# Attention inner loop: four exp slots, a separate bf16 buffer for the softmax row sums, and two key tiles per step

A Trainium2 kernel in raw Bass for eight cores, reviewed for correctness before it was run.

## The reference

~~~python
import numpy as np
import jax
import jax.numpy as jnp
def _softmax(x, axis=-1):
    return jax.nn.softmax(x, axis=axis)
def _gelu(x):
    return jax.nn.gelu(x, approximate=True)
def _silu(x):
    return jax.nn.silu(x)
def _sigmoid(x):
    return jax.nn.sigmoid(x)
def _layernorm(x, axis=-1, eps=1e-5):
    m = jnp.mean(x, axis=axis, keepdims=True)
    v = jnp.var(x, axis=axis, keepdims=True)
    return (x - m) / jnp.sqrt(v + eps)
def _scatter_add(tgt, idx, src, axis=0):
    return tgt.at[idx].add(src)
def _segment_sum(src, seg, n):
    return jax.ops.segment_sum(src, seg, n)
kernel_name = 'mk_seq_preln_d2_jaxref_1024_c0d6e6'
def setup_inputs(seed: int = 0):
    np.random.seed(seed)
    _w = jnp.asarray
    def _L0_attn_setup():
        import math
        import jax, jax.numpy as jnp
        import numpy as np
        D_MODEL = 1024
        N_HEADS = 16
        D_K = D_MODEL // N_HEADS
        D_C = 256
        B, S = (2, 2048)
        key = jax.random.key(seed)
        ks = jax.random.split(key, 7)
        sd = lambda fan_in: 1.0 / math.sqrt(fan_in)
        return {'x': jax.random.normal(ks[0], (B, S, D_MODEL), dtype=jnp.float32), 'W_dq': jax.random.uniform(ks[1], (D_MODEL, D_C), minval=-sd(D_MODEL), maxval=sd(D_MODEL), dtype=jnp.float32), 'W_uq': jax.random.uniform(ks[2], (D_C, N_HEADS * D_K), minval=-sd(D_C), maxval=sd(D_C), dtype=jnp.float32), 'W_dkv': jax.random.uniform(ks[3], (D_MODEL, D_C), minval=-sd(D_MODEL), maxval=sd(D_MODEL), dtype=jnp.float32), 'W_uk': jax.random.uniform(ks[4], (D_C, N_HEADS * D_K), minval=-sd(D_C), maxval=sd(D_C), dtype=jnp.float32), 'W_uv': jax.random.uniform(ks[5], (D_C, N_HEADS * D_K), minval=-sd(D_C), maxval=sd(D_C), dtype=jnp.float32), 'W_o': jax.random.uniform(ks[6], (N_HEADS * D_K, D_MODEL), minval=-sd(N_HEADS * D_K), maxval=sd(N_HEADS * D_K), dtype=jnp.float32)}
    _L0_attn_in = _L0_attn_setup()
    def _L0_ffn_setup():
        import jax, jax.numpy as jnp
        import numpy as np
        THRESHOLD = 0.1
        key = jax.random.key(seed)
        k1, k2, k3 = jax.random.split(key, 3)
        B, S, D, E = (4, 4096, 1024, 8)
        inputs = jax.random.normal(k1, (B, S, D), dtype=jnp.float32)
        gate_w = jax.random.normal(k2, (D, E), dtype=jnp.float32) * 0.02
        gate_b = jnp.zeros((E,), dtype=jnp.float32)
        expert_w = jax.random.normal(k3, (E, D, D), dtype=jnp.float32) * 0.02
        expert_b = jnp.zeros((E, D), dtype=jnp.float32)
        return {'inputs': inputs, 'gate_w': gate_w, 'gate_b': gate_b, 'expert_w': expert_w, 'expert_b': expert_b}
    _L0_ffn_in = _L0_ffn_setup()
    def _L1_attn_setup():
        import jax, jax.numpy as jnp
        import numpy as np
        H = 1024
        NH = 16
        HD = H // NH
        EPS = 1e-05
        def _attn_block(x, ln_gamma, ln_beta, W_qkv, b_qkv, W_out, b_out):
            B, S, _ = x.shape
            mu = jnp.mean(x, axis=-1, keepdims=True)
            var = jnp.mean(jnp.square(x - mu), axis=-1, keepdims=True)
            xn = (x - mu) / jnp.sqrt(var + EPS) * ln_gamma + ln_beta
            qkv = jnp.einsum('bsh,oh->bso', xn, W_qkv) + b_qkv
            qkv = qkv.reshape(B, S, 3, NH, HD).transpose(2, 0, 3, 1, 4)
            q, k, v = (qkv[0], qkv[1], qkv[2])
            scores = jnp.einsum('bhqd,bhkd->bhqk', q, k) / jnp.sqrt(jnp.asarray(HD, x.dtype))
            probs = jax.nn.softmax(scores, axis=-1)
            ctx = jnp.einsum('bhqk,bhkd->bhqd', probs, v)
            ctx = ctx.transpose(0, 2, 1, 3).reshape(B, S, H)
            out = jnp.einsum('bsh,oh->bso', ctx, W_out) + b_out
            return x + out
        key = jax.random.key(seed)
        ks = jax.random.split(key, 5)
        b_qkv = float(np.sqrt(6.0 / (H + 3 * H)))
        b_out = float(np.sqrt(6.0 / (H + H)))
        return {'hidden_states': jax.random.normal(ks[0], (2, 2048, H), dtype=jnp.float32), 'ln_gamma': jnp.ones((H,), jnp.float32), 'ln_beta': jnp.zeros((H,), jnp.float32), 'W_qkv': jax.random.uniform(ks[1], (3 * H, H), jnp.float32, -b_qkv, b_qkv), 'b_qkv': jnp.zeros((3 * H,), jnp.float32), 'W_out': jax.random.uniform(ks[2], (H, H), jnp.float32, -b_out, b_out), 'b_out': jnp.zeros((H,), jnp.float32)}
    _L1_attn_in = _L1_attn_setup()
    def _L1_ffn_setup():
        import jax, jax.numpy as jnp
        import numpy as np
        B, S, D = (8, 8192, 1024)
        H, GS, K = (16, 16, 64)
        HD = D // H
        DH4 = D // 4
        key = jax.random.key(seed)
        ks = jax.random.split(key, 8)
        def w(k, shape):
            fan_in = shape[0]
            return jax.random.normal(k, shape, dtype=jnp.float32) / np.sqrt(fan_in).astype(np.float32)
        return {'hidden_states': jax.random.normal(ks[0], (B, S, D), dtype=jnp.float32), 'Wq': w(ks[1], (D, D)), 'Wk': w(ks[2], (D, D)), 'Wv': w(ks[3], (D, D)), 'Wo': w(ks[4], (D, D)), 'Ws1': w(ks[5], (D, DH4)), 'bs1': jnp.zeros((DH4,), dtype=jnp.float32), 'Ws2': w(ks[6], (DH4, 1)), 'bs2': jnp.zeros((1,), dtype=jnp.float32)}
    _L1_ffn_in = _L1_ffn_setup()
    _d = {
        "L0_attn_x": _L0_attn_in["x"],
        "L0_attn_W_dq": _L0_attn_in["W_dq"],
        "L0_attn_W_uq": _L0_attn_in["W_uq"],
        "L0_attn_W_dkv": _L0_attn_in["W_dkv"],
        "L0_attn_W_uk": _L0_attn_in["W_uk"],
        "L0_attn_W_uv": _L0_attn_in["W_uv"],
        "L0_attn_W_o": _L0_attn_in["W_o"],
        "L0_ffn_gate_w": _L0_ffn_in["gate_w"],
        "L0_ffn_gate_b": _L0_ffn_in["gate_b"],
        "L0_ffn_expert_w": _L0_ffn_in["expert_w"],
        "L0_ffn_expert_b": _L0_ffn_in["expert_b"],
        "L1_attn_ln_gamma": _L1_attn_in["ln_gamma"],
        "L1_attn_ln_beta": _L1_attn_in["ln_beta"],
        "L1_attn_W_qkv": _L1_attn_in["W_qkv"],
        "L1_attn_b_qkv": _L1_attn_in["b_qkv"],
        "L1_attn_W_out": _L1_attn_in["W_out"],
        "L1_attn_b_out": _L1_attn_in["b_out"],
        "L1_ffn_Wq": _L1_ffn_in["Wq"],
        "L1_ffn_Wk": _L1_ffn_in["Wk"],
        "L1_ffn_Wv": _L1_ffn_in["Wv"],
        "L1_ffn_Wo": _L1_ffn_in["Wo"],
        "L1_ffn_Ws1": _L1_ffn_in["Ws1"],
        "L1_ffn_bs1": _L1_ffn_in["bs1"],
        "L1_ffn_Ws2": _L1_ffn_in["Ws2"],
        "L1_ffn_bs2": _L1_ffn_in["bs2"],
    }
    _x0 = _d["L0_attn_x"]
    _d["L0_attn_x"] = jax.random.normal(jax.random.fold_in(jax.random.key(seed), 1), (16, 2048, 1024), dtype=_x0.dtype)
    del _x0
    return _d
def reference(L0_attn_x, L0_attn_W_dq, L0_attn_W_uq, L0_attn_W_dkv, L0_attn_W_uk, L0_attn_W_uv, L0_attn_W_o, L0_ffn_gate_w, L0_ffn_gate_b, L0_ffn_expert_w, L0_ffn_expert_b, L1_attn_ln_gamma, L1_attn_ln_beta, L1_attn_W_qkv, L1_attn_b_qkv, L1_attn_W_out, L1_attn_b_out, L1_ffn_Wq, L1_ffn_Wk, L1_ffn_Wv, L1_ffn_Wo, L1_ffn_Ws1, L1_ffn_bs1, L1_ffn_Ws2, L1_ffn_bs2):
    def _L0_attn_ref(x, W_dq, W_uq, W_dkv, W_uk, W_uv, W_o):
        import math
        import jax, jax.numpy as jnp
        import numpy as np
        D_MODEL = 1024
        N_HEADS = 16
        D_K = D_MODEL // N_HEADS
        D_C = 256
        B, S = (2, 2048)
        Bx, Sx, _ = x.shape
        c_q = x @ W_dq
        Q = (c_q @ W_uq).reshape(Bx, Sx, N_HEADS, D_K)
        c_kv = x @ W_dkv
        K = (c_kv @ W_uk).reshape(Bx, Sx, N_HEADS, D_K)
        V = (c_kv @ W_uv).reshape(Bx, Sx, N_HEADS, D_K)
        scores = jnp.einsum('bqhd,bkhd->bhqk', Q, K) / math.sqrt(D_K)
        causal = jnp.tril(jnp.ones((Sx, Sx), dtype=bool))
        scores = jnp.where(causal, scores, -jnp.inf)
        attn = jax.nn.softmax(scores, axis=-1)
        out = jnp.einsum('bhqk,bkhd->bqhd', attn, V).reshape(Bx, Sx, N_HEADS * D_K)
        return out @ W_o
    def _L0_ffn_ref(inputs, gate_w, gate_b, expert_w, expert_b):
        import jax, jax.numpy as jnp
        import numpy as np
        THRESHOLD = 0.1
        d = inputs.shape[-1]
        x = inputs.reshape(-1, d)
        gate_logits = jax.nn.softmax(x @ gate_w + gate_b, axis=-1)
        selected = (gate_logits >= THRESHOLD).astype(x.dtype)
        weights = gate_logits * selected
        wsum = jnp.sum(weights, axis=-1, keepdims=True)
        weights = weights / jnp.where(wsum == 0, jnp.ones_like(wsum), wsum)
        E = expert_w.shape[0]
        out = jnp.zeros((x.shape[0], expert_w.shape[-1]), dtype=x.dtype)
        for e in range(E):
            out = out + weights[:, e:e + 1] * (x @ expert_w[e] + expert_b[e])
        return out.reshape(*inputs.shape[:-1], out.shape[-1])
    def _L1_attn_ref(hidden_states, ln_gamma, ln_beta, W_qkv, b_qkv, W_out, b_out):
        import jax, jax.numpy as jnp
        import numpy as np
        H = 1024
        NH = 16
        HD = H // NH
        EPS = 1e-05
        def _attn_block(x, ln_gamma, ln_beta, W_qkv, b_qkv, W_out, b_out):
            B, S, _ = x.shape
            mu = jnp.mean(x, axis=-1, keepdims=True)
            var = jnp.mean(jnp.square(x - mu), axis=-1, keepdims=True)
            xn = (x - mu) / jnp.sqrt(var + EPS) * ln_gamma + ln_beta
            qkv = jnp.einsum('bsh,oh->bso', xn, W_qkv) + b_qkv
            qkv = qkv.reshape(B, S, 3, NH, HD).transpose(2, 0, 3, 1, 4)
            q, k, v = (qkv[0], qkv[1], qkv[2])
            scores = jnp.einsum('bhqd,bhkd->bhqk', q, k) / jnp.sqrt(jnp.asarray(HD, x.dtype))
            probs = jax.nn.softmax(scores, axis=-1)
            ctx = jnp.einsum('bhqk,bhkd->bhqd', probs, v)
            ctx = ctx.transpose(0, 2, 1, 3).reshape(B, S, H)
            out = jnp.einsum('bsh,oh->bso', ctx, W_out) + b_out
            return x + out
        return _attn_block(hidden_states, ln_gamma, ln_beta, W_qkv, b_qkv, W_out, b_out)
    def _L1_ffn_ref(hidden_states, Wq, Wk, Wv, Wo, Ws1, bs1, Ws2, bs2):
        import jax, jax.numpy as jnp
        import numpy as np
        B, S, D = (8, 8192, 1024)
        H, GS, K = (16, 16, 64)
        HD = D // H
        DH4 = D // 4
        b, s, d = hidden_states.shape
        n_total_groups = s // GS
        groups = hidden_states.reshape(b, n_total_groups, GS, d).mean(axis=2)
        h = jax.nn.relu(jnp.einsum('bgd,df->bgf', groups, Ws1) + bs1)
        scores = (jnp.einsum('bgf,fo->bgo', h, Ws2) + bs2)[..., 0]
        probs = jax.nn.softmax(scores, axis=-1)
        _, top_idx = jax.lax.top_k(probs, K)
        sel = jnp.take_along_axis(groups, top_idx[:, :, None], axis=1)
        Q = jnp.einsum('bkd,de->bke', sel, Wq).reshape(b, K, H, HD).transpose(0, 2, 1, 3)
        Kt = jnp.einsum('bkd,de->bke', sel, Wk).reshape(b, K, H, HD).transpose(0, 2, 1, 3)
        V = jnp.einsum('bkd,de->bke', sel, Wv).reshape(b, K, H, HD).transpose(0, 2, 1, 3)
        attn = jax.nn.softmax(jnp.einsum('bhqd,bhkd->bhqk', Q, Kt) / np.sqrt(HD).astype(np.float32), axis=-1)
        ctx = jnp.einsum('bhqk,bhkd->bhqd', attn, V)
        out_g = jnp.einsum('bkd,de->bke', ctx.transpose(0, 2, 1, 3).reshape(b, K, d), Wo)
        pos = top_idx[:, :, None] * GS + jnp.arange(GS)
        vals = jnp.broadcast_to(out_g[:, :, None, :], (b, K, GS, d))
        out = jnp.zeros((b, s, d), dtype=hidden_states.dtype)
        out = out.at[jnp.arange(b)[:, None, None], pos].set(vals)
        return out
    x = L0_attn_x
    x = x + _L0_attn_ref(_layernorm(x, axis=-1), L0_attn_W_dq, L0_attn_W_uq, L0_attn_W_dkv, L0_attn_W_uk, L0_attn_W_uv, L0_attn_W_o)
    x = x + _L0_ffn_ref(_layernorm(x, axis=-1), L0_ffn_gate_w, L0_ffn_gate_b, L0_ffn_expert_w, L0_ffn_expert_b)
    x = x + _L1_attn_ref(_layernorm(x, axis=-1), L1_attn_ln_gamma, L1_attn_ln_beta, L1_attn_W_qkv, L1_attn_b_qkv, L1_attn_W_out, L1_attn_b_out)
    x = x + _L1_ffn_ref(_layernorm(x, axis=-1), L1_ffn_Wq, L1_ffn_Wk, L1_ffn_Wv, L1_ffn_Wo, L1_ffn_Ws1, L1_ffn_bs1, L1_ffn_Ws2, L1_ffn_bs2)
    return x
~~~

## The kernel before

This version passed the check below.

Parts that the change does not touch are left out, as marked.

~~~python
import math
from collections import defaultdict
import numpy as np
import concourse.bass as bass
import concourse.mybir as mybir
from concourse.bass_utils import run_bass_kernel_spmd
F32 = mybir.dt.float32
BF16 = mybir.dt.bfloat16
AF = mybir.ActivationFunctionType
ALU = mybir.AluOpType
AX = mybir.AxisListType
S = 2048
DM = 1024
NH = 16
HD = 64
DC = 256
NE = 8
GS = 16
NT = S // 128
EPS = 1e-5
NEG = -1.0e30
N_CORES = 8
SEQ_PER_CORE = 2
ENGINES = ("tensor", "scalar", "vector", "gpsimd", "sync")
# ... lines 25 to 42 left out
AUXF_W = 128 + 248 + 128 + 4 + 4
AUXB_W = 576
# ... lines 45 to 85 left out
IN_SHAPES = {
# ... lines 87 to 95 left out
class Prog:
    def __init__(self, nc):
        self.nc = nc
        self.sem = {e: nc.alloc_semaphore("sem_" + e) for e in ENGINES}
# ... lines 100 to 104 left out
    def _waits(self, eng, after):
# ... lines 106 to 118 left out
        for key, val in need.items():
            if self.seen[(eng, key)] < val:
                self.seen[(eng, key)] = val
                out.append((key, val))
        return out
    def op(self, eng, fn, *after, sig=True):
        waits = self._waits(eng, after)
        tok = None
        if sig:
            self.count[eng] += 1
            tok = (eng, self.count[eng])
        self.items[eng].append((fn, waits, eng if sig else None, 1))
        return tok
    def pe(self, fn, *after, sig=False):
# ... lines 133 to 137 left out
    def dma(self, eng, fn, lane, *after):
        if lane not in self.sem:
            self.sem[lane] = self.nc.alloc_semaphore("dma_" + lane)
            self.lane_engine[lane] = eng
        assert self.lane_engine[lane] == eng, lane
        waits = self._waits(eng, after)
        self.count[lane] += 16
        self.items[eng].append((fn, waits, lane, 16))
        return (lane, self.count[lane])
    def finish(self):
        for lane, eng in self.lane_engine.items():
            self.items[eng].append((None, [(lane, self.count[lane])], None, 0))
    def emit(self):
        with self.nc.Block() as blk:
            for name in ENGINES:
                def section(obj, name=name):
                    for fn, waits, sig, by in self.items[name]:
                        hold = waits
                        last = None
                        if waits and fn is not None and by != 16:
                            hold, last = waits[:-1], waits[-1]
                        for key, val in hold:
                            obj.wait_ge(self.sem[key], val)
                        if fn is None:
                            continue
                        ins = fn(obj)
                        if last is not None:
                            ins.wait_op(self.sem[last[0]], last[1], "sem-ge")
                        if sig is not None:
                            ins.then_inc(self.sem[sig], by)
                getattr(blk, name)(section)
P0, P1, P2, P3, P4, P5, P6, P_END = (0, 16384, 32768, 40960, 53248, 59392,
                                     63488, 67584)
WOUT_SPLIT = 6
class Core:
    def __init__(self, nc, n_seq):
        self.nc = nc
        self.P = Prog(nc)
        a = nc.alloc_sbuf_tensor
        self.xres = a("xres", [128, NT * DM], F32).ap()
        self.pool = a("pool", [128, P_END], BF16).ap()
        self.poolf = self.pool.bitcast(F32)
        self.auxf = a("auxf", [128, AUXF_W], F32).ap()
        self.auxb = a("auxb", [128, AUXB_W], BF16).ap()
        self.bn = a("bn", [128, 4 * 12], F32).ap()
        self.mv = a("mv", [128, NT * 2], F32).ap()
        self.lnv = a("lnv", [128, NT * 2], F32).ap()
        self.rs = a("rs", [128, NT * 2], F32).ap()
        self.hs = a("hs", [128, NT * 2], F32).ap()
        self.cst = a("cst", [128, 8], F32).ap()
        self.vl1 = a("vl1", [128, 32], F32).ap()
        self.bvb = a("bvb", [128, 512], F32).ap()
        self.nrm = a("nrm", [128, 32], F32).ap()
        self.m8 = a("m8", [128, 8], BF16).ap()
        self.at4 = a("at4", [128, 1024], BF16).ap()
        self.zt = a("zt", [128, 32], F32).ap()
        self.negc = a("negc", [128, 2], F32).ap()
        self.gw = a("gw", [128, 128], BF16).ap()
        self.gwf = a("gwf", [128, 64], F32).ap()
        self.gb = a("gb", [128, 8], F32).ap()
        self.gt = a("gt", [128, 96], F32).ap()
        self.w32 = a("w32", [128, 128], F32).ap()
        self.w16 = a("w16", [128, 256], BF16).ap()
        self.ps = nc.alloc_psum_tensor("ps", [128, 4096], F32).ap()
        self.psb = self.ps.bitcast(BF16)
        self.idf = self.auxf[:, 0:128]
        self.auxg = self.auxf[:, 128:376]
        self.tril = self.auxf[:, 376:504]
        self.mask4 = self.auxf[:, 504:508]
        self.mhl = self.auxf[:, 508:512]
        self.idb = self.auxb[:, 0:128]
        self.ones = self.auxb[:, 128:256]
        self.low = self.auxb[:, 256:512]
        self.neg = self.auxb[:, 512:576]
        self.d = {k: nc.dram_tensor(k, v, F32, kind="ExternalInput").ap()
                  for k, v in IN_SHAPES.items()}
        self.x_d = nc.dram_tensor("x", [n_seq, S, DM], F32,
                                  kind="ExternalInput").ap()
        self.brow_d = nc.dram_tensor("brow", [2, DM], BF16).ap()
        self.brow = self.pl(P4 + 2048, DM, 0, 2)
        self.zr_d = nc.dram_tensor("zr", [4, 2, 512], F32).ap()
        self.out_d = nc.dram_tensor("out", [n_seq, S, DM], F32,
                                    kind="ExternalOutput").ap()
        self.n_seq = n_seq
        self.xt = [None] * NT
        self.slot_no = 0
        self.block_no = 0
        self.scale_at = 0
        self.zc_free = self.rz_free = None
        self.zt_free, self.zr_free = {}, {}
        self.sq_free = None
        self.m8_free = None
        self.slot_exp = {}
        self.slot_free = {}
        self.fill_no = 0
        self.fb = (6, 7)
    def slot(self, g):
        k = g % 5
        return self.at4 if k == 4 else self.pl(P5 + k * 1024, 1024)
    def pl(self, off, w, p0=0, p1=128):
        return self.pool[p0:p1, off:off + w]
    def plf(self, off, w, p0=0, p1=128):
        return self.poolf[p0:p1, off // 2:off // 2 + w]
    def bank(self, b, w=512, c0=0, p0=0, p1=128):
        return self.ps[p0:p1, b * 512 + c0:b * 512 + c0 + w]
    def bankb(self, b, w=1024, c0=0):
        return self.psb[:, b * 1024 + c0:b * 1024 + c0 + w]
    def x(self, t, c0=0, w=DM):
        return self.xres[:, t * DM + c0:t * DM + c0 + w]
    def mm(self, out, lhsT, rhs, start, stop, *after, sig=False, pos=None):
        if pos is None:
            return self.P.pe(lambda e: e.matmul(out, lhsT, rhs, start=start,
                                                stop=stop), *after, sig=sig)
        return self.P.pe(lambda e: e.matmul(out, lhsT, rhs, start=start,
                                            stop=stop, tile_position=pos),
                         *after, sig=sig)
    def mm64(self, out, lhsT, rhs, start, stop, *after, sig=False):
        for h in range(2):
            tok = self.mm(out[64 * h:64 * h + 64], lhsT[:, 64 * h:64 * h + 64],
                          rhs, start, stop, *(after if h == 0 else ()),
                          sig=sig and h == 1, pos=(0, 64 * h))
        return tok
    def transp(self, out, src, ident, *after, sig=False):
# ... lines 261 to 265 left out
    def load_consts(self):
        P = self.P
        self.t_auxf = self.load("auxf", self.auxf, self.d["aux_f"], eng="sync")
        self.t_auxb = self.load("auxb", self.auxb, self.d["aux_b"])
        a = P.dve(lambda e: e.memset(self.cst[:, 0:1], float(EPS)))
        self.t_cst = P.dve(lambda e: e.memset(self.cst[:, 1:2],
                                              float(EPS * EPS)))
    def load_small(self):
        self.t_vl1 = self.load("vl1", self.vl1, self.d["v_l1"], eng="sync")
        self.t_gwf = self.load("gwf", self.gwf, self.d["w_gate"], eng="sync")
        self.t_gb = self.load("gb", self.gb,
                              self.d["b_gate"][0].partition_broadcast(128),
                              eng="sync")
        P = self.P
        gw3 = self.gw.rearrange("p (c n) -> p c n", n=16)
        gf3 = self.gwf.rearrange("p (c n) -> p c n", n=8)
        t = P.dve(lambda e: e.tensor_copy(gw3[:, :, 0:8], gf3), self.t_gwf)
        self.t_gw = P.dve(lambda e: e.tensor_tensor(
            gw3[:, :, 8:16], gf3, gw3[:, :, 0:8], ALU.subtract), t)
        raw = self.plf(P6, DM, 0, 2)
        hi = self.plf(P6 + 2048, DM, 0, 2)
        row = self.at4[0:2]
        t = self.load("blo", raw, self.d["b_l1o"][0].partition_broadcast(2),
                      eng="sync")
        t1 = P.dve(lambda e: e.tensor_copy(row, raw), t)
        t2 = P.dve(lambda e: e.tensor_tensor(hi, raw, row, ALU.subtract), t1)
        t3 = P.dve(lambda e: e.tensor_scalar(hi, hi, self.mhl[0:2, 3:4], None,
                                             ALU.mult), t2, self.t_auxf)
        t4 = P.dve(lambda e: e.scalar_tensor_tensor(
            row, row, self.mhl[0:2, 2:3], hi, ALU.mult, ALU.add), t3)
        self.t_brow_d = self.load("brs", self.brow_d, row, t4, eng="sync")
    def load_x(self, seq):
        src = self.x_d[seq].rearrange("(t p) d -> p t d", p=128)
        dst = self.xres.rearrange("p (t d) -> p t d", d=DM)
        for b in range(8):
            t = self.load(f"x{b}", dst[:, 2 * b:2 * b + 2],
                          src[:, 2 * b:2 * b + 2], self.xt[2 * b],
                          self.xt[2 * b + 1], eng="sync")
            self.xt[2 * b] = self.xt[2 * b + 1] = t
    def ln_stats(self, g, second=False):
        self.ln_moments(2 * g)
        return self.ln_rstd(g, self.ln_moments(2 * g + 1), second)
    def ln_moments(self, t):
        P = self.P
# ... lines 310 to 315 left out
    def ln_rstd(self, g, t3, second=False):
        P = self.P
# ... lines 318 to 332 left out
    def ln_apply(self, t, dst, which, *after):
        P = self.P
# ... lines 335 to 351 left out
    def norm_max(self, hp, i, t_sq, bank):
        P = self.P
        col = self.nrm[:, (hp % 2) * 16 + i:(hp % 2) * 16 + i + 1]
        for j in range(4):
            tm = self.mm(self.bank(bank, p0=32 * j, p1=32 * j + 32),
                         self.ones[:, 0:32], self.pl(P6 + j * 512, 512),
                         True, True,
                         *([t_sq] + P.bank_free[bank] if j == 0 else []),
# ... lines 360 to 368 left out
    def norm_guard(self, hp, bank):
        P = self.P
# ... lines 371 to 395 left out
        self.guard_root = root
        self.guard_at = self.now + 4
    def projections(self, hp, keys, queries, values):
        for j in range(4):
            yield from keys(j)
            ts = self.square(j, self.pl(P3 + (hp % 2) * 2048 + j * 512, 512),
                             self.t_k[hp], self.sq_free)
        for j in range(4):
            yield from queries(j)
            if j == 0:
                yield from self.norm_max(hp, 0, ts, self.fbank())
            tq = self.square(j, self.pl(self.qc + hp * 2048 + j * 512, 512),
                             self.t_q[hp], self.sq_free)
        yield from values()
        yield from self.norm_max(hp, 1, tq, self.fbank())
        yield 1.0
        yield from self.norm_guard(hp, self.fbank())
    def attention(self, causal, qc, proj, extra):
        P = self.P
        kbuf = lambda hp: P3 + (hp % 2) * 2048
        vbuf = lambda hp: P3 + 8192 - ((hp // 2) % 2) * 4096
        slots = []
        for hp in range(8):
            for qb in range(4):
                nkt = 4 * (qb + 1) if causal else NT
                for kt in range(nkt):
                    r = kt - 4 * qb if causal and kt >= 4 * qb else -1
                    slots.append((hp, qb, kt, nkt, r, max(r, 0) * 128))
        cost = [512 - s[5] + 32 for s in slots]
        work = {hp: sum(c for c, s in zip(cost, slots) if s[0] == hp)
                for hp in range(8)}
        n = len(slots)
        base = self.slot_no
        t_s = {}
        self.ctx_tok = {}
        self.t_ctx_hp = {}
        ctx_free, z_free = [list(P.bank_free[4])], [list(P.bank_free[5])]
        t_sum, t_ctx, t_cc = {}, {}, {}
        later = []
        self.scale_at = 0
        def scores(i):
            hp, qb, kt, nkt, r, c0 = slots[i]
            sl = (base + i) % 2
            g = base + i
            waits = [self.slot_exp.get(g - 2)]
            if g - 2 < base:
                waits += P.bank_free[2 * sl] + P.bank_free[2 * sl + 1]
            waits += [self.t_k[hp], self.t_q[hp]]
            for h in range(2):
                tok = self.mm(
                    self.bank(2 * sl + h, 512 - c0, c0),
                    self.pl(kbuf(hp) + kt * 128, 128, 64 * h, 64 * h + 64),
                    self.pl(qc + hp * 2048 + qb * 512 + c0, 512 - c0, 64 * h,
                            64 * h + 64),
                    True, r < 0, *(waits if h == 0 else []),
                    sig=(h == 1 and r < 0), pos=(64 * h, 0))
            for j in range(4 if r >= 0 else 0):
                h, k = j % 2, j // 2
                tok = self.mm(
                    self.bank(2 * sl + h, 64, c0 + 64 * k),
                    self.low[64 * h:64 * h + 64, 128 * k:128 * k + 128],
                    self.neg[64 * h:64 * h + 64], False, k == 1,
                    sig=(j == 3), pos=(64 * h, 0))
            t_s[i] = tok
        def expo(i):
            hp, qb, kt, nkt, r, c0 = slots[i]
            g = base + i
            sl = g % 2
            src = self.ps[:, 2 * sl * 512:2 * sl * 512 + 1024].rearrange(
                "p (h c) -> p h c", h=2)[:, :, c0:512]
            at = self.slot(g).rearrange("p (h c) -> p h c", h=2)
            bias = self.negc[:, hp % 2:hp % 2 + 1]
            tok = P.act(lambda e: e.activation(at[:, :, c0:512], src, AF.Exp,
                                               bias=bias, scale=1.0),
                        t_s[i], self.slot_free.get(g - 5), self.t_negc[hp],
                        *self.attn_free)
            self.slot_exp[g] = tok
            self.hp_exp_done[hp] = tok
        def run_of(i):
            kt, r = slots[i][2], slots[i][4]
            w = 4 if r < 0 else 2
            return i - kt % w, i - kt % w + w - 1
        def run_sum(i):
            c0 = slots[i][5]
            first, last = run_of(i)
            if i == first:
                return
            g = base + i
            view = lambda k: self.slot(k).rearrange(
                "p (h c) -> p h c", h=2)[:, :, c0:512]
            out, new = view(g - 1), view(g)
            acc = out if i == first + 1 else view(g - 2)
            t_sum[i] = P.dve(lambda e: e.tensor_tensor(out, acc, new,
                                                       ALU.add),
                             self.slot_exp[g], t_ctx[i - 1],
                             t_sum.get(i - 1) if i > first + 1 else None)
            if i > first + 1:
                self.slot_free[g - 2] = t_sum[i]
        def ctx(i):
            hp, qb, kt, nkt, r, c0 = slots[i]
            g = base + i
            waits = [self.slot_exp[g], self.t_v[hp // 2]]
            if kt == 0:
                waits += ctx_free[0]
            for h in range(2):
                lhsT = self.pl(vbuf(hp) + kt * 256 + (hp % 2) * 128 + h * 64,
                               64)
                tok = self.mm(
                    self.bank(4, 512 - c0, c0, 64 * h, 64 * h + 64), lhsT,
                    self.slot(g)[:, h * 512 + c0:h * 512 + 512], kt == 0,
                    kt == nkt - 1, *(waits if h == 0 else []), sig=(h == 1),
                    pos=(0, 64 * h))
            t_ctx[i] = tok
            self.t_ctx_hp[hp] = tok
            if kt == nkt - 1:
                dst = self.pl(qc + hp * 2048 + qb * 512, 512)
                t_cc[(hp, qb)] = P.dve(lambda e: e.tensor_copy(
                    dst, self.bank(4)), tok)
                ctx_free[0] = [t_cc[(hp, qb)]]
        def sums(i):
            hp, qb, kt, nkt, r, c0 = slots[i]
            first, last = run_of(i)
            if i != last:
                return
            g = base + i
            c0 = slots[first][5]
            waits = [t_sum[i]]
            if kt == last - first:
                waits += z_free[0]
            for h in range(2):
                tok = self.mm(
                    self.bank(5, 512 - c0, c0, 64 * h, 64 * h + 64),
                    self.ones[:, 0:64],
                    self.slot(g - 1)[:, h * 512 + c0:h * 512 + 512],
                    kt == last - first, kt == nkt - 1,
                    *(waits if h == 0 else []), sig=(h == 1),
                    pos=(0, 64 * h))
            self.slot_free[g - 1] = tok
            self.slot_free[g] = [t_ctx[i], t_sum[i]]
            self.attn_done = tok
            if kt == nkt - 1:
                self.finish_block(hp, qb, tok, t_cc[(hp, qb)], z_free, later,
                                  i)
        def drain(g):
            for _ in g:
                pass
        self.hp_exp_done = {}
        self.t_negc = {}
        self.now = 0
        drain(proj(0))
        self.guard_root()
        self.guard_root = None
        at_hp = -1
        fill = None
        left = credit = 0.0
        scores(0)
        for i in range(n + 2):
            self.now = i
            hp = slots[min(i, n - 1)][0]
            if hp != at_hp:
                if fill is not None:
                    drain(fill)
                if self.guard_root is not None:
                    self.guard_root()
                    self.guard_root = None
                at_hp = hp
                parts, units = [], 0.0
                if hp < 7:
                    parts.append(proj(hp + 1))
                    units += (self.proj_units if hp < 6 else
                              self.proj_units_7)
                ex, eu = extra(hp)
                if ex is not None:
                    parts.append(ex)
                    units += eu
                def chain(parts=parts):
                    for p in parts:
                        yield from p
                fill = chain()
                rate = units / (work[hp] - 2048)
                credit = 0.0
            if 1 <= i <= n:
                run_sum(i - 1)
            if i + 1 < n:
                if slots[i + 1][0] != hp:
                    drain(fill)
                    fill = iter(())
                scores(i + 1)
            if i < n:
                expo(i)
                credit += rate * cost[i]
                while credit > 0:
                    u = next(fill, None)
                    if u is None:
                        break
                    credit -= u
            if self.guard_root is not None and i >= self.guard_at:
                self.guard_root()
                self.guard_root = None
            while later and later[0][0] <= i:
                later.pop(0)[2]()
            if 1 <= i <= n:
                ctx(i - 1)
            if i >= 2:
                sums(i - 2)
        while later:
            later.pop(0)[2]()
        drain(fill)
        self.slot_no = base + n
        for b in (0, 1):
            P.bank_free[b] = [self.slot_exp[base + n - 1],
                              self.slot_exp[base + n - 2]]
        for b in (2, 3):
            P.bank_free[b] = P.bank_free[0]
        P.bank_free[4], P.bank_free[5] = ctx_free[0], z_free[0]
    def finish_block(self, hp, qb, tok, t_cc, z_free, later, i):
        P = self.P
        n = self.block_no
        self.block_no += 1
        k = n % 4
        zc, rz = self.plf(P6 + 2048, 512), self.plf(P6 + 3072, 512)
        zt = self.zt[:, k * 8:k * 8 + 8]
        dst = self.pl(self.qc + hp * 2048 + qb * 512, 512)
# ... lines 619 to 621 left out
        for h in range(2):
            td = self.load("zspread", zt[64 * h:64 * h + 64],
                           zc[64 * h:64 * h + 1].rearrange(
                               "o (p c) -> o p c", c=8),
                           t1, self.zt_free.get(n - 4))
        self.zc_free = td
        state = {}
        def recip():
            tr = P.dve(lambda e: e.reciprocal(zt, zt), td)
            state["row"] = self.zt_free[n] = self.load(
                "zrow", self.zr_d[k].rearrange("h (p c) -> (h p) c", c=8), zt,
                tr, self.zr_free.get(n - 4), eng="sync")
        def spread():
            for h in range(2):
                tb = self.load("zbcast", rz[64 * h:64 * h + 64],
                               self.zr_d[k][h].partition_broadcast(64),
                               state["row"], self.rz_free, eng="sync")
            state["rz"] = self.zr_free[n] = self.last_bcast = tb
        def scale():
            self.rz_free = P.dve(lambda e: e.tensor_tensor(
                dst, dst, rz, ALU.mult), state["rz"], t_cc)
            self.ctx_tok[(hp, qb)] = self.rz_free
        at = max(i + 10, self.scale_at)
        self.scale_at = at + 4
        later.append((i + 7, 2, recip))
        later.append((at, 1, spread))
        later.append((at + 4, 0, scale))
        later.sort(key=lambda v: v[:2])
    def fbank(self):
        self.fill_no += 1
        return self.fb[self.fill_no % 2]
    def wout_part(self, qc, wo, c_lo, c_hi, t, oh, bank, *after, bias=False,
                  paired=False):
        P = self.P
# ... lines 656 to 658 left out
        for j, c in enumerate(range(c_lo, c_hi)):
            tm = mm(self.bank(bank),
                         self.pl(qc + c * 2048 + t * 128, 128),
                         self.pl(wo + c * 1024 + oh * 512, 512), j == 0,
                         j == k - 1 and not bias,
                         *([list(after), P.bank_free[bank]] +
                           [self.ctx_tok[(cc, qb)] for cc in range(c_lo, c_hi)]
                           if j == 0 else []),
                         sig=(j == k - 1 and not bias))
            yield 1.0
        if bias:
            tm = mm(self.bank(bank), self.ones[0:2, :],
                         self.brow[:, oh * 512:oh * 512 + 512], False, True,
                         self.t_brow, sig=True)
# ... lines 673 to 678 left out
    def l0_pre(self, seq):
        P = self.P
# ... lines 681 to 721 left out
        for k in range(8 + 3):
            if k < 8:
                norm(k)
            if 1 <= k < 9:
                transposes(2 * k - 2)
                transposes(2 * k - 1)
            if k >= 3 and (k - 3) % 2 == 0 and (k - 3) // 2 < 4:
                cproj((k - 3) // 2)
        cproj_done = self.t_cq[3]
        assert cproj_done is not None
        self.t_pre = cproj_done
        self.w0a_free = tuple([t_mm[3]])
    def l0_attention(self, seq):
        P = self.P
# ... lines 736 to 738 left out
        self.t_k, self.t_q, self.t_v = {}, {}, {}
        self.proj_units, self.proj_units_7 = 8 + 8 + 8 + 3.5, 16 + 3.5
        def vtiles(pair, t0, t1):
            vb = P3 + 8192 - (pair % 2) * 4096
            for t in range(t0, t1, 2):
                b = self.fbank()
                for j in range(2):
                    for cc in range(2):
                        tm = self.mm64(
# ... lines 748 to 751 left out
                            *([self.t_pre, self.t_w0b, P.bank_free[b],
                               self.p3_free] if j == 0 and cc == 0 else []),
                            sig=(j == 1 and cc == 1))
                        yield 0.5
                dst = self.pl(vb + t * 256, 512)
                te = P.dve(lambda e, dst=dst, b=b: e.tensor_copy(
                    dst, self.bank(b)), tm,
                    self.v_free.get(pair - 2))
                P.bank_free[b] = [te]
                self.t_v[pair] = te
        def chunk(hp, which, j):
# ... lines 763 to 765 left out
            for cc in range(2):
                tm = self.mm64(
# ... lines 768 to 770 left out
                    *([self.t_pre, self.t_w0b, P.bank_free[b], self.p3_free,
                       self.p0_free] if cc == 0 else []), sig=(cc == 1))
                yield 1.0
            dst = self.pl(reg + j * 512, 512)
            if which == 0:
                te = P.dve(lambda e: e.tensor_copy(dst, self.bank(b)), tm,
                           self.k_free.get(hp - 2))
                self.t_k[hp] = te
            else:
                te = P.dve(lambda e: e.tensor_scalar(
                    dst, self.bank(b), 0.125, None, ALU.mult), tm)
                self.t_q[hp] = te
            P.bank_free[b] = [te]
        def values(hp):
            if hp == 0:
                yield from vtiles(0, 0, 16)
            elif hp % 2 == 1 and hp < 7:
                yield from vtiles(hp // 2 + 1, 0, 8)
            elif hp % 2 == 0:
                yield from vtiles(hp // 2, 8, 16)
        def proj(hp):
            yield from self.projections(
                hp, lambda j: chunk(hp, 0, j), lambda j: chunk(hp, 1, j),
                lambda: values(hp))
        self.run_layer(True, qc, wo, proj, self.t_w0o)
    def run_layer(self, causal, qc, wo, proj, t_wo):
        self.qc = qc
        def split():
            for t in range(NT):
                for oh in range(2):
                    yield from self.wout_part(qc, wo, 0, WOUT_SPLIT, t, oh,
                                              self.fbank(), t_wo,
                                              paired=True)
        gen = split()
        units = 32.0 * WOUT_SPLIT
        def part(count):
            done = 0.0
            while done < count:
                u = next(gen, None)
                if u is None:
                    return
                done += u
                yield u
        last = (units + self.proj_units_7) / 2
        def extra(hp):
            if hp == 6:
                return part(units - last), units - last
            if hp == 7:
                return gen, last
            return None, 0.0
        self.k_free = HpDone(self)
        self.v_free = PairDone(self)
        self.attention(causal, qc, proj, extra)
        for _ in gen:
            pass
    def moe(self, seq):
        P = self.P
# ... lines 828 to 854 left out
        def bias_rows():
# ... lines 856 to 860 left out
            self.t_be = P.dve(lambda e: e.scalar_tensor_tensor(
                bh, bh, self.mhl[0:16, 0:1], blo, ALU.mult, ALU.add), t)
        def wo2(t, oh):
            for _ in self.wout_part(qc, wo, WOUT_SPLIT, 8, t, oh, bank()):
# ... lines 865 to 1013 left out
        LAG = 8
# ... lines 1015 to 1113 left out
    def l1_scales(self, g, tm):
        P = self.P
# ... lines 1116 to 1124 left out
    def l1_apply(self, t):
        P = self.P
# ... lines 1127 to 1133 left out
    def l1_transposes(self, t, after):
        P = self.P
# ... lines 1136 to 1153 left out
    def l1_values(self, pair, t0, t1):
        P = self.P
# ... lines 1156 to 1158 left out
        for t in range(t0, t1, 2):
            b = self.fbank()
            for j in range(2):
                for c in range(8):
                    tm = mm(
# ... lines 1164 to 1166 left out
                        *([self.u_ev[t // 2], self.t_wv[pair], P.bank_free[b]]
                          if j == 0 and c == 0 else []),
                        sig=(j == 1 and c == 7))
                    yield 0.5
            dst = self.pl(vb + t * 256, 512).rearrange(
                "p (j n) -> p j n", j=2)
            bv = self.bvb[:, h:h + 256].unsqueeze(1).to_broadcast(
                [128, 2, 256])
            te = P.dve(lambda e, dst=dst, b=b, bv=bv: e.tensor_tensor(
                dst, self.bank(b).rearrange("p (j n) -> p j n", j=2), bv,
                ALU.add), tm, self.t_bv[pair],
                self.v_free.get(pair - 2) if pair > 1 else self.t_be,
                self.w_moe_done if pair else None)
            P.bank_free[b] = [te]
# ... lines 1181 to 1185 left out
    def l1_attention(self, seq):
        P = self.P
        ut, qc, wo = P0, P1, P2
        self.t_k, self.t_q = {}, {}
        self.proj_units, self.proj_units_7 = 32 + 32 + 32 + 3.5, 64 + 3.5
        def chunk(hp, which, j):
            wb = P4 + (hp % 2) * 2048 + (1 - which) * 1024
# ... lines 1193 to 1195 left out
            for c in range(8):
                tm = self.mm64(
                    self.bank(b), self.pl(wb + c * 128, 128),
                    self.pl(ut + c * 2048 + j * 512, 512), c == 0, c == 7,
                    *([self.t_ut, self.t_wqk[hp], P.bank_free[b]]
                      if c == 0 else []), sig=(c == 7))
                yield 1.0
            dst = self.pl(reg + j * 512, 512)
            bc = self.vl1[:, col:col + 1]
            if which == 0:
                te = P.dve(lambda e: e.tensor_scalar(
                    dst, self.bank(b), bc, None, ALU.add), tm,
                    self.k_free.get(hp - 2), self.w_moe_done)
                self.t_k[hp] = te
            else:
                te = P.dve(lambda e: e.tensor_scalar(
                    dst, self.bank(b), bc, 0.125, ALU.add, ALU.mult),
                    tm, self.w_moe_done)
                self.t_q[hp] = te
            P.bank_free[b] = [te]
            if which == 1 and j == 3:
                if hp < 6:
                    self.l1_qk(hp + 2, tm)
                if hp == 7:
                    self.ut_done = tm
        def values(hp):
            if hp % 2 == 1 and hp < 7:
                yield from self.l1_values(hp // 2 + 1, 0, 8)
            elif hp % 2 == 0 and hp:
                yield from self.l1_values(hp // 2, 8, 16)
        def proj(hp):
            yield from self.projections(
                hp, lambda j: chunk(hp, 0, j), lambda j: chunk(hp, 1, j),
                lambda: values(hp))
        self.run_layer(False, qc, wo, proj, self.t_w1o)
    def l1f(self, seq):
        P = self.P
        qc, wo = P1, P2
        fq, fk, fv, fo = P0, P0 + 8192, P3, P2
        g32, gt32 = P6, P6 + 2048
        gtb, qt, kt, vg = P5, P5 + 1024, P5 + 2048, P5 + 3072
        at, rz, o2, sq = P1, P1 + 2048, P1 + 4096, P1 + 6144
        ctg = P4 + 4096
        exm = P1 + 14336
        adone = self.attn_done
        t_fq = self.load("fq", self.pl(fq, 8192), self.d["w_fq"], self.ut_done,
                         self.last_bcast)
        t_fk = self.load("fk", self.pl(fk, 8192), self.d["w_fk"], self.ut_done,
                         self.last_bcast)
        t_fv = self.load("fv", self.pl(fv, 8192), self.d["w_fv"], adone,
                         self.last_bcast)
        t_s1 = self.load("fs1", self.plf(P3 + 8192, 2048), self.d["w_fs1"],
                         adone, eng="sync")
# ... lines 1249 to 1255 left out
        def step(k):
            if k < NT:
# ... lines 1258 to 1261 left out
                if k % 2 == 1:
                    ts = self.ln_stats(k // 2)
                    for t in (k - 1, k):
                        x_done[t] = self.ln_apply(
                            t, self.plf(P5 + (t % 4) * 2048, 1024), 0, ts,
                            g_done.get(t - 4), adone, self.rz_free,
                            self.zc_free)
            t = k - 3
            if 0 <= t < NT:
                for dh in range(2):
                    g_done[t] = self.mm(
                        self.bank(dh), self.auxg[:, 120 - 8 * t:248 - 8 * t],
                        self.plf(P5 + (t % 4) * 2048 + dh * 1024, 512),
                        t == 0, t == NT - 1,
                        *([x_done[t]] + (P.bank_free[dh] if t == 0 else [])),
# ... lines 1277 to 1500 left out
    def build(self):
        P = self.P
# ... lines 1503 to 1528 left out
class HpDone:
    def __init__(self, core):
        self.core = core
    def get(self, hp):
        return self.core.hp_exp_done.get(hp)
class PairDone:
    def __init__(self, core):
        self.core = core
    def get(self, pair):
        return self.core.t_ctx_hp.get(2 * pair + 1)
def build_core_program(n_seq=SEQ_PER_CORE):
# ... lines 1540 to 1555 left out
~~~

## The change

The change drops the fifth exp slot and reuses its SBUF as `zsum`, a dedicated accumulator for the softmax denominators, so exp tiles are no longer overwritten in place. A run of key tiles is summed into `zsum` on the vector engine, and one ones-matmul per run adds it to bank 5. Runs are two tiles long in the causal layer, four in the full layer, and four on the causal diagonal. The main loop now handles two key tiles per step and splits the projection fill around the sums matmul, so the tensor engine has longer independent stretches of work.

~~~diff
--- before.py
+++ after.py
@@ -188,9 +188,9 @@
         self.vl1 = a("vl1", [128, 32], F32).ap()
         self.bvb = a("bvb", [128, 512], F32).ap()
         self.nrm = a("nrm", [128, 32], F32).ap()
         self.m8 = a("m8", [128, 8], BF16).ap()
-        self.at4 = a("at4", [128, 1024], BF16).ap()
+        self.zsum = a("zsum", [128, 1024], BF16).ap()
         self.zt = a("zt", [128, 32], F32).ap()
         self.negc = a("negc", [128, 2], F32).ap()
         self.gw = a("gw", [128, 128], BF16).ap()
         self.gwf = a("gwf", [128, 64], F32).ap()
@@ -227,14 +227,13 @@
         self.zt_free, self.zr_free = {}, {}
         self.sq_free = None
         self.m8_free = None
         self.slot_exp = {}
-        self.slot_free = {}
         self.fill_no = 0
         self.fb = (6, 7)
+        self.z_done = None
     def slot(self, g):
-        k = g % 5
-        return self.at4 if k == 4 else self.pl(P5 + k * 1024, 1024)
+        return self.pl(P5 + (g % 4) * 1024, 1024)
     def pl(self, off, w, p0=0, p1=128):
         return self.pool[p0:p1, off:off + w]
     def plf(self, off, w, p0=0, p1=128):
         return self.poolf[p0:p1, off // 2:off // 2 + w]
@@ -283,9 +282,9 @@
         self.t_gw = P.dve(lambda e: e.tensor_tensor(
             gw3[:, :, 8:16], gf3, gw3[:, :, 0:8], ALU.subtract), t)
         raw = self.plf(P6, DM, 0, 2)
         hi = self.plf(P6 + 2048, DM, 0, 2)
-        row = self.at4[0:2]
+        row = self.zsum[0:2]
         t = self.load("blo", raw, self.d["b_l1o"][0].partition_broadcast(2),
                       eng="sync")
         t1 = P.dve(lambda e: e.tensor_copy(row, raw), t)
         t2 = P.dve(lambda e: e.tensor_tensor(hi, raw, row, ALU.subtract), t1)
@@ -464,34 +463,42 @@
             src = self.ps[:, 2 * sl * 512:2 * sl * 512 + 1024].rearrange(
                 "p (h c) -> p h c", h=2)[:, :, c0:512]
             at = self.slot(g).rearrange("p (h c) -> p h c", h=2)
             bias = self.negc[:, hp % 2:hp % 2 + 1]
+            free = []
+            if i >= 4:
+                free = [t_ctx[i - 4], t_sum[max(i - 4, run_of(i - 4)[0] + 1)]]
             tok = P.act(lambda e: e.activation(at[:, :, c0:512], src, AF.Exp,
                                                bias=bias, scale=1.0),
-                        t_s[i], self.slot_free.get(g - 5), self.t_negc[hp],
-                        *self.attn_free)
+                        t_s[i], self.t_negc[hp], *free, *self.attn_free)
             self.slot_exp[g] = tok
             self.hp_exp_done[hp] = tok
         def run_of(i):
             kt, r = slots[i][2], slots[i][4]
-            w = 4 if r < 0 else 2
+            w = self.run if r < 0 else 4
             return i - kt % w, i - kt % w + w - 1
+        zv = self.zsum.rearrange("p (h c) -> p h c", h=2)
         def run_sum(i):
             c0 = slots[i][5]
             first, last = run_of(i)
             if i == first:
                 return
             g = base + i
-            view = lambda k: self.slot(k).rearrange(
-                "p (h c) -> p h c", h=2)[:, :, c0:512]
-            out, new = view(g - 1), view(g)
-            acc = out if i == first + 1 else view(g - 2)
+            view = lambda k, a, b: self.slot(k).rearrange(
+                "p (h c) -> p h c", h=2)[:, :, a:b]
+            waits = [self.slot_exp[g], *self.attn_free]
+            if i == first + 1:
+                waits += [self.slot_exp[g - 1], self.z_done]
+                if c0:
+                    head, one = zv[:, :, 0:c0], view(g - 1, 0, c0)
+                    P.dve(lambda e: e.tensor_copy(head, one), *waits)
+                acc = view(g - 1, c0, 512)
+            else:
+                acc = zv[:, :, c0:512]
+                waits.append(t_sum[i - 1])
+            new, out = view(g, c0, 512), zv[:, :, c0:512]
             t_sum[i] = P.dve(lambda e: e.tensor_tensor(out, acc, new,
-                                                       ALU.add),
-                             self.slot_exp[g], t_ctx[i - 1],
-                             t_sum.get(i - 1) if i > first + 1 else None)
-            if i > first + 1:
-                self.slot_free[g - 2] = t_sum[i]
+                                                       ALU.add), *waits)
         def ctx(i):
             hp, qb, kt, nkt, r, c0 = slots[i]
             g = base + i
             waits = [self.slot_exp[g], self.t_v[hp // 2]]
@@ -516,23 +523,19 @@
             hp, qb, kt, nkt, r, c0 = slots[i]
             first, last = run_of(i)
             if i != last:
                 return
-            g = base + i
-            c0 = slots[first][5]
             waits = [t_sum[i]]
             if kt == last - first:
                 waits += z_free[0]
             for h in range(2):
                 tok = self.mm(
-                    self.bank(5, 512 - c0, c0, 64 * h, 64 * h + 64),
-                    self.ones[:, 0:64],
-                    self.slot(g - 1)[:, h * 512 + c0:h * 512 + 512],
+                    self.bank(5, p0=64 * h, p1=64 * h + 64),
+                    self.ones[:, 0:64], self.zsum[:, h * 512:h * 512 + 512],
                     kt == last - first, kt == nkt - 1,
                     *(waits if h == 0 else []), sig=(h == 1),
                     pos=(0, 64 * h))
-            self.slot_free[g - 1] = tok
-            self.slot_free[g] = [t_ctx[i], t_sum[i]]
+            self.z_done = tok
             self.attn_done = tok
             if kt == nkt - 1:
                 self.finish_block(hp, qb, tok, t_cc[(hp, qb)], z_free, later,
                                   i)
@@ -544,61 +547,69 @@
         self.now = 0
         drain(proj(0))
         self.guard_root()
         self.guard_root = None
-        at_hp = -1
         fill = None
-        left = credit = 0.0
-        scores(0)
-        for i in range(n + 2):
-            self.now = i
-            hp = slots[min(i, n - 1)][0]
-            if hp != at_hp:
-                if fill is not None:
-                    drain(fill)
-                if self.guard_root is not None:
-                    self.guard_root()
-                    self.guard_root = None
-                at_hp = hp
-                parts, units = [], 0.0
-                if hp < 7:
-                    parts.append(proj(hp + 1))
-                    units += (self.proj_units if hp < 6 else
-                              self.proj_units_7)
-                ex, eu = extra(hp)
-                if ex is not None:
-                    parts.append(ex)
-                    units += eu
-                def chain(parts=parts):
-                    for p in parts:
-                        yield from p
-                fill = chain()
-                rate = units / (work[hp] - 2048)
-                credit = 0.0
-            if 1 <= i <= n:
-                run_sum(i - 1)
-            if i + 1 < n:
-                if slots[i + 1][0] != hp:
-                    drain(fill)
-                    fill = iter(())
-                scores(i + 1)
-            if i < n:
-                expo(i)
-                credit += rate * cost[i]
-                while credit > 0:
-                    u = next(fill, None)
-                    if u is None:
-                        break
-                    credit -= u
-            if self.guard_root is not None and i >= self.guard_at:
+        rate = credit = 0.0
+        def guard(at):
+            if self.guard_root is not None and at >= self.guard_at:
                 self.guard_root()
                 self.guard_root = None
-            while later and later[0][0] <= i:
+        def start_fill(hp):
+            parts, units = [], 0.0
+            if hp < 7:
+                parts.append(proj(hp + 1))
+                units += self.proj_units if hp < 6 else self.proj_units_7
+            ex, eu = extra(hp)
+            if ex is not None:
+                parts.append(ex)
+                units += eu
+            def chain():
+                for p in parts:
+                    yield from p
+            return chain(), units / (work[hp] - 2048)
+        def run_fill(limit):
+            nonlocal credit
+            while credit > limit:
+                u = next(fill, None)
+                if u is None:
+                    return
+                credit -= u
+        scores(0)
+        expo(0)
+        fill, rate = start_fill(0)
+        for s in range(n // 2 + 1):
+            i = self.now = 2 * s
+            turn = i + 2 < n and slots[i + 2][0] != slots[i][0]
+            if turn:
+                drain(fill)
+            if i + 1 < n:
+                scores(i + 1)
+            if i + 2 < n:
+                scores(i + 2)
+            if i + 1 < n:
+                expo(i + 1)
+            if i < n:
+                run_sum(i)
+            if s:
+                ctx(i - 2)
+                ctx(i - 1)
+            guard(i + n if turn else i)
+            if i + 2 < n:
+                expo(i + 2)
+            if turn:
+                fill, rate = start_fill(slots[i + 2][0])
+                credit = 0.0
+            if i < n:
+                credit += rate * (cost[i + 1] + cost[min(i + 2, n - 1)])
+            run_fill(credit / 2)
+            if s:
+                sums(i - 1)
+            if i < n:
+                run_sum(i + 1)
+            run_fill(0.0)
+            while later and later[0][0] <= i + 1:
                 later.pop(0)[2]()
-            if 1 <= i <= n:
-                ctx(i - 1)
-            if i >= 2:
-                sums(i - 2)
         while later:
             later.pop(0)[2]()
         drain(fill)
         self.slot_no = base + n
@@ -791,8 +802,9 @@
         def proj(hp):
             yield from self.projections(
                 hp, lambda j: chunk(hp, 0, j), lambda j: chunk(hp, 1, j),
                 lambda: values(hp))
+        self.run = 2
         self.run_layer(True, qc, wo, proj, self.t_w0o)
     def run_layer(self, causal, qc, wo, proj, t_wo):
         self.qc = qc
         def split():
@@ -1226,8 +1238,9 @@
         def proj(hp):
             yield from self.projections(
                 hp, lambda j: chunk(hp, 0, j), lambda j: chunk(hp, 1, j),
                 lambda: values(hp))
+        self.run = 4
         self.run_layer(False, qc, wo, proj, self.t_w1o)
     def l1f(self, seq):
         P = self.P
         qc, wo = P1, P2
~~~

## The check

The check is the build for the chip, then a run in the instruction-level simulator with its race detector on. The run must end, and the outputs must be finite and agree with the reference within bounds. The ways it can end:

A. it passes
B. a data race: two accesses to the same memory (SBUF, PSUM or DRAM) that nothing orders, a PSUM bank conflict among them
C. a semaphore race: a wait that different increments can meet, or an increment or clear that is not ordered with a wait and can change what the wait sees
D. deadlock or hang: instructions wait on each other for ever, whether the build finds the cycle, the simulator stops, or the run times out
E. NaN or inf turns up in an output or on the way
F. wrong values: finite, but they differ from the reference by more than the check allows
G. a read of memory that was never written or still holds another tile's data, or an access out of bounds
H. the build refuses the kernel: no space, an operand or instruction that the hardware rules do not allow, or a check of the builder such as low-precision accumulation
I. the chip stops the program with an error

## The review, before the run

**Deadlock.** Every wait is a token returned by an operation already traced, and each engine runs in trace order. A cycle therefore cannot form. The real risks are a token that does not exist yet and a missing edge.

**Exp slots (ACT writes; PE and DVE read).** Slot `g % 4` is reused after four tiles. `expo(i)` waits for `t_ctx[i - 4]` and `t_sum[max(i - 4, run_of(i - 4)[0] + 1)]`. The first tile of a run is read by the sum of the next tile, and the `max` covers that.
- At step i, `expo(i + 1)` needs `t_ctx[i-3]` from step i-2's successor trip and `t_sum[i-3]`. Index i-3 is odd, so it is never the first of a run, and both tokens exist.
- `expo(i + 2)` needs `t_ctx[i-2]`, traced a few lines earlier in the same step, and `t_sum[i-2]` or `t_sum[i-1]`, both from step i-2.
- The first four tiles rely on `attn_free`. They also wait on `t_s`, whose PE count follows every earlier context matmul. That in turn follows `t_k`, a DVE count later than the old sums. Dropping `slot_free` across layers is safe.

**zsum (DVE writes, PE reads).** The run's first write waits for `self.z_done`. For a run starting at even f, that write is `run_sum(f + 1)`. `sums(i - 1)`, which is `sums(f-1)`, is traced just before it in the same step, so `z_done` is the right token. Later adds wait for `t_sum[i - 1]`. The Trainium skill's VectorE page says program order alone does not make a same-engine read-after-write safe, and that wait supplies the order. `sums` waits for `t_sum[last]`, whose DVE count also covers the unnamed head copy.

**Coverage on the diagonal.** c0 is 0, 128, 256, 384. At r=1 the head copy fills 0:128 and the add fills 128:512. Then 256:512 and 384:512 accumulate. All 512 columns of both halves are written before the full-width matmul, and stale columns of a partially written slot are never read.

**Bank 5 flags.** In the causal layer, start falls at kt=1 for qb>0 and kt=3 for qb=0. In the full layer it falls at kt=3. Each happens once per block, because the diagonal at qb>0 has kt=4qb+3, never 3. Start covers the whole bank width.

**Score banks 0–3.** `scores(i + 1)` needs exp i-1 and `scores(i + 2)` needs exp i. Both were traced in the previous step, or before the loop for exp 0.

**Head-pair turn.** Pair lengths are 40 and 64, both even, and n is 320 or 512. `drain(fill)` precedes the new pair's scores, and `guard(i + n if turn else i)` forces the bias before `expo(i + 2)`. The new fill starts after `expo(i + 1)`, so `hp_exp_done` is final for K reuse. The old pair's last context tokens appear one step later. V tiles are 17 or 65 units into the fill and a turn step grants about 1 to 4.5 units, so `t_ctx_hp` is final by then.

**Deferred normalisation.** The keys i+7, `at` and at+4 and the sort are unchanged, so the trace order of `recip`, `spread` and `scale` is the same. A `zrow` transfer still follows the wait on the previous one in the sync queue. `ctx_tok` for output tiles 12–15 is needed only 144 units into the split product, beyond pair 6's share.

**After attention.** `attn_done` is the last sums matmul. It covers every context matmul and, through `t_sum`, every DVE slot read.

**Numerics.** bf16 runs of four already existed. Causal off-diagonal runs get shorter, and the diagonal gains at most two roundings per element before a 128-partition sum.

**Least trust.** The place is `row = self.zsum[0:2]`. Its DMA to `brow_d` must finish before the first `run_sum` write, when `z_done` is None. That write waits for `attn_free` and for exps 0 and 1. The same dependence ordered the old `at4` slot's first exp, which passed. Omitted code that still names `at4` or `slot_free` would stop the build.

Chances: A 0.87, B 0.05, C 0.01, D 0.01, E 0.005, F 0.02, G 0.01, H 0.02, I 0.005.

Forecast: A.

## The result

The version passed the check. It also gave the right result on a Trainium2 chip.

## Why

The run ended cleanly, so the race detector found no missing edge in it. The places below are those where the change could most easily have dropped one.

**`zsum` being refilled while the tensor engine still reads it.** There is one `zsum`, not one per run. Its first write in a run is at index f + 1, where f is the first tile, and that write carries `waits += [self.slot_exp[g - 1], self.z_done]`. Runs are two or four tiles long and start at even indices, so this write always comes from `run_sum(i + 1)`. In the same trip, except the layer's first, `sums(i - 1)` is traced just before it and sets `self.z_done = tok`. The earlier call `run_sum(i)` either returns at `if i == first` or continues an open run, so it never needs the newest `z_done`. Moving `run_sum(i + 1)` above `sums(i - 1)` would have handed it an older token, or None, and left the write unordered against the matmul's read (not run).

**Full-width sums on the diagonal.** The ones-matmul now reads all 512 columns of each half, while diagonal tiles hold only columns from c0 up. Two lines make this right. `w = self.run if r < 0 else 4` starts every diagonal run at c0 = 0, and the `head` copy fills columns 0 to 127 at the second tile. Had the diagonal kept runs of two, the pair r = 2, 3 would have copied columns 0 to 383 of a slot in which the r = 2 tile wrote only columns from 256. Stale slot contents would have entered the denominators (not run).

**Exp slots.** There are now four. `expo(i)` waits for `t_ctx[i - 4]` and for a sum token. A tile that opens a run is read by the next tile's sum, so the index is `max(i - 4, run_of(i - 4)[0] + 1)`. Both tokens exist when they are looked up: for `expo(i + 2)`, `ctx(i - 2)` is traced earlier in the same trip and `run_sum(i - 1)` in the previous one. The old sum overwrote an exp slot and so had to wait for `t_ctx[i - 1]`. The new one writes only `zsum`, so that wait is not needed.

**Score banks.** `scores` uses `self.slot_exp.get(g - 2)`, which silently gives None for a token not yet traced. `scores(i + 2)` needs the exp of tile i, traced as `expo(i + 2)` of the previous trip or by `expo(0)` before the loop. Had that exp been traced after this lookup, the lookup would have given None and raised nothing (not run).

**Head-pair changes.** A pair has 40 tiles in the causal layer and 64 in the full one. Both are even, so a change always falls between i + 1 and i + 2. `drain(fill)` comes before the new pair's scores. If that drain is what reaches the end of `norm_guard`, `guard_at` becomes `self.now + 4` and a plain `guard(i)` would not fire; `guard(i + n if turn else i)` forces it before `expo(i + 2)` needs `self.t_negc[hp]`.

**Bank 5 accumulation.** `kt == last - first` holds once per block: at kt = 3 in the full layer and for qb = 0, and at kt = 1 for causal qb > 0.

**Not settled.** The DMA that reads `row = self.zsum[0:2]` must finish before the first `run_sum` write, when `z_done` is None. That write carries `*self.attn_free`, whose contents are in lines left out. The pass shows that the accesses were ordered, but not by which edge. The same holds for the first four exp slots of each layer, where `free` is empty.

## On a chip

A simulator pass does not by itself show that the code meets the chip's own timing and starting PSUM state; the Trainium skill's PSUM page says that within one runtime process data and written-bits persist there from whatever ran before on that core. Here the stated chip run gave the right result, which closes that for the run made. How fast the new schedule is on the chip rests on nothing shown.

## The review in hindsight

The forecast was right. The deciding step was "For a run starting at even f, that write is `run_sum(f + 1)`. `sums(i - 1)`, which is `sums(f-1)`, is traced just before it in the same step, so `z_done` is the right token." It checked trace order rather than only the presence of a wait, and this is what protects the single accumulator. The column-by-column walk along the diagonal closed the other large risk.

One phrase is wrong: `t_ctx[i-3]` is said to come "from step i-2's successor trip". `ctx(i - 3)` is traced in the trip whose index is i-2 itself, as its second `ctx` call. The successor of that trip is the current one, where `expo(i + 1)` is traced before any `ctx`. The conclusion that the token exists still holds.

The place given the least trust, the reuse of `zsum` for the bias row, is one that the printed lines do not fully settle, and the review argued it from the earlier version's pass. That was a reasonable basis, since both first writes carry `attn_free`.

## What to carry to other kernels

When a loop is re-pipelined and tokens are kept in Python variables or dictionaries, check at each use that the token wanted has already been traced by that point, in this trip or an earlier one: a plain variable or a key that is overwritten gives the older token, and `.get` on a key not yet set gives none, both without a message. When a partial-width operand becomes full-width, list which columns each tile of a run writes, and from which source columns, and check that every column has been written from fresh data before the wide read. When a loop handles two items per trip, check that every boundary inside it falls on an even index.
